# A change to a kernel

A Trainium2 kernel in raw Bass. Each change is traced through the code before it is run; then its result is given, and at the end why.

## The inputs

From the reference program:

~~~python
kernel_name = 'mk_vit_tower_postln_d1_tok_img768_r4_f451af'
~~~

The reference program's inputs, by name, type and shape:

~~~text
x: float32 [64, 3, 112, 112]
L0_tok_offset_w: float32 [512, 3, 16, 16]
L0_tok_offset_b: float32 [512]
L0_tok_dconv_w: float32 [192, 3, 16, 16]
L0_tok_bn_gamma: float32 [192]
L0_tok_bn_beta: float32 [192]
L0_attn_Wq: float32 [192, 192]
L0_attn_bq: float32 [192]
L0_attn_Wk: float32 [192, 192]
L0_attn_bk: float32 [192]
L0_attn_Wv: float32 [192, 192]
L0_attn_bv: float32 [192]
L0_attn_Wo: float32 [192, 192]
L0_attn_bo: float32 [192]
L0_attn_lambda_q1: float32 [16]
L0_attn_lambda_k1: float32 [16]
L0_attn_lambda_q2: float32 [16]
L0_attn_lambda_k2: float32 [16]
L0_attn_norm_weight: float32 [32]
L0_ffn_router_w: float32 [8, 192]
L0_ffn_probe_w: float32 [24, 192]
L0_ffn_router_emb: float32 [8, 24]
L0_ffn_fatigue: float32 [8]
L0_ffn_energy: float32 [8]
L0_ffn_w_fast1: float32 [8, 192, 768]
L0_ffn_w_slow1: float32 [8, 192, 768]
L0_ffn_h_fast1: float32 [8, 192, 768]
L0_ffn_m_gate1: float32 [8]
L0_ffn_b1: float32 [8, 768]
L0_ffn_w_fast2: float32 [8, 768, 192]
L0_ffn_w_slow2: float32 [8, 768, 192]
L0_ffn_h_fast2: float32 [8, 768, 192]
L0_ffn_m_gate2: float32 [8]
L0_ffn_b2: float32 [8, 192]
~~~

## The kernel

This version passes the check below. Parts that the changes do not touch are left out, as marked.

~~~python
from contextlib import ExitStack
import concourse.bass as bass
from concourse import mybir
F32 = mybir.dt.float32
I32 = mybir.dt.int32
U32 = mybir.dt.uint32
ALU = mybir.AluOpType
ACT = mybir.ActivationFunctionType
AX = mybir.AxisListType
B, C, IMG = 64, 3, 112
PT = 16
NP = IMG // PT
K = PT * PT
O = 192
HO = O // 2
BG = 16
STR = NP * BG
G = B // BG
U = G * NP
N = NP * NP
T = B * N
# ... lines 22 to 25 left out
SCALE = HD ** -0.5
LAMBDA_INIT = 0.8
E, H, DR = 8, 768, 24
RC = 2 * E + DR
RT = 128
TILES = -(-(2 * T) // RT) + E - 1
SLOTS = TILES * RT
YRING = 8
PICKED = 21
AGGREGATED = 50
R = 2
TAPS = 2 * R + 1
XR, XC = PT + 2 * R, IMG + 2 * R
# ... lines 39 to 47 stand in the diff
    return bass.AP(tensor=view.tensor, offset=view.offset + offset, ap=[list(view.ap[0])] + [list(d) for d in dims])
def tokenizer(nc, d, YT, dwT, far, ident, ones):
    with ExitStack() as ctx:
        def sb(name, shape, dt=F32):
            return ctx.enter_context(nc.sbuf_tensor(name, shape, dt))
        def sem(name):
            return ctx.enter_context(nc.semaphore(name))
        def ps(name, banks):
            return ctx.enter_context(nc.psum_tensor(name, [128, banks * 512], F32))
        xs = [sb(f"xs{s}", [STR, C, XR, XC]) for s in range(2)]
# ... lines 58 to 64 stand in the diff
        off = [sb(f"off{s}", [STR, 2, K]) for s in range(2)]
        owT = sb("owT", [128, BLK, 2, K])
# ... lines 67 to 73 stand in the diff
        psT = ps("psT", 2)
        psO = ps("psO", 1)
        psS = [ps(f"psS{s}", 2) for s in range(2)]
        psY = ps("psY", 1)
        w_in = sem("w_in")
        w_turned = sem("w_turned")
        w_copied = sem("w_copied")
        consts = sem("consts")
        halo_zero = sem("halo_zero")
        xs_in = [sem(f"xs_in{s}") for s in range(2)]
        patch_ready = sem("patch_ready")
        patch_free = sem("patch_free")
# ... lines 86 to 91 left out
        hats_ready = sem("hats_ready")
        wts_ready = sem("wts_ready")
        wts_free = sem("wts_free")
        prod_dve = sem("prod_dve")
        prod_pool = sem("prod_pool")
        prod_free = sem("prod_free")
        summed = sem("summed")
        smp_ready = sem("smp_ready")
        y_done = sem("y_done")
        y_ready = sem("y_ready")
        checked = sem("checked")
        worst_ready = sem("worst_ready")
        worst_summed = sem("worst_summed")
        far_ready = sem("far_ready")
        def block_cols(psum, blk, rows=128, cols=STR):
            at = blk * STR if blk < 4 else 512 + (blk - 4) * STR
            return psum[0:rows, at:at + cols]
# ... lines 109 to 114 stand in the diff
            pixels = strided(view, (c * XR + i) * XC + pw * PT, [[1, TAPS], [XC, PT], [1, PT]])
            shape = "p j (r w) -> p j r w"
            return eng.tensor_tensor(prods[n % PRING][:, :, :].rearrange(shape, r=PT), pixels,
                                     wts[i][:, :, :].rearrange(shape, r=PT), ALU.mult)
        with nc.Block() as block:
            @block.sync
            def _(sp):
                for t in range(4):
                    raw = bass.AP(tensor=prods[t][:, :, :].tensor, offset=0, ap=[[TAPS * K, STR], [1, C * K]])
                    sp.dma_start(raw, d["offset_w"].rearrange("o c h w -> o (c h w)")[t * STR:(t + 1) * STR, :]).then_inc(w_in, 16)
                raw = bass.AP(tensor=prods[4][:, :, :].tensor, offset=0, ap=[[TAPS * K, 64], [1, C * K]])
                sp.dma_start(raw, d["offset_w"].rearrange("o c h w -> o (c h w)")[4 * STR:512, :]).then_inc(w_in, 16)
                for t in range(2):
                    raw = bass.AP(tensor=wts[t][:, :, :].tensor, offset=0, ap=[[TAPS * K, HO], [1, C * K]])
                    sp.dma_start(raw, d["dconv_w"].rearrange("o c h w -> o (c h w)")[t * HO:(t + 1) * HO, :]).then_inc(w_in, 16)
                sp.dma_start(obias[:, :], d["offset_b"].rearrange("(a n) -> a n", a=1)).then_inc(w_in, 16)
                def load_strips(g):
                    s = g % 2
                    images = d["x"][g * BG:(g + 1) * BG]
                    if g < 2:
                        sp.wait_ge(halo_zero, g + 1)
                    else:
                        done = (g - 1) * NP
# ... lines 138 to 140 left out
                    for q in range(NP):
                        r0, r1 = max(q * PT - R, 0), min((q + 1) * PT + R, IMG)
                        top = r0 - (q * PT - R)
                        for c in range(C):
                            sp.dma_start(xs[s][q * BG:(q + 1) * BG, c, top:top + r1 - r0, R:R + IMG],
# ... lines 146 to 148 left out
                for u in range(U):
                    sp.wait_ge(off_ready, u + 1)
                    sp.dma_start(d["off_all"][u // NP, :, u % NP, :], off[u % 2][:, :, :].rearrange("p a k -> p (a k)"))\
                        .then_inc(off_stored[u % 2], 16)
                    if u % NP == 2 and NP < u < (G - 1) * NP:
                        load_strips(u // NP + 1)
                for s in range(2):
                    sp.wait_ge(off_stored[s], 16 * (U // 2))
            @block.gpsimd
            def _(pool):
                pool.memset(ident[:, :], 0.0).then_inc(consts, 1)
                pool.memset(ones[:, :], 1.0).then_inc(consts, 1)
                pool.memset(tapb[:, 0:1], float(R))
                pool.memset(reach[:, :], -2.0 * R)
                for j in range(1, TAPS):
                    last = pool.memset(tapb[:, j:j + 1], float(R - j))
# ... lines 165 to 169 left out
                with pool.Fori(0, 2) as it:
                    for k in range(U // 2):
                        s, slot = k % 2, (k // NP) % 2
                        if k % NP == 0:
                            pool.wait_ge(xs_in[slot], (it + 1) * (16 * XDMA))
                        pool.wait_ge(hats_ready, it * (U // 2) + (k + 1))
                        n = 0
                        for i in range(TAPS):
                            pool.wait_ge(wts_free, it * (TAPS * U // 2) + (TAPS * k + i + 1))
                            pool.tensor_tensor(wts[i][:, :, :],
                                               strided(hats[s][:, :, :, :], i * K, [[0, TAPS], [1, K]]),
                                               hats[s][:, 1, :, :], ALU.mult).then_inc(wts_ready, 1)
                            for c in range(C):
# ... lines 183 to 189 stand in the diff
                for s in range(2):
                    dve.memset(xs[s][:, :, :, 0:R], 0.0)
                    dve.memset(xs[s][:, :, :, XC - R:XC], 0.0)
                    dve.memset(xs[s][0:BG, :, 0:R, R:R + IMG], 0.0)
                    dve.memset(xs[s][STR - BG:STR, :, XR - R:XR, R:R + IMG], 0.0).then_inc(halo_zero, 1)
                dve.memset(YT[:, :, T:TP], 0.0)
                with dve.Fori(0, 2) as it:
                    for k in range(U // 2):
                        g2, pw = divmod(k, NP)
                        if pw == 0:
                            dve.wait_ge(xs_in[g2], (it + 1) * (16 * XDMA))
                        for n in DVE_PRODS:
                            if n % C == 0 or n == DVE_PRODS[0]:
# ... lines 203 to 215 stand in the diff
                dve.tensor_scalar(far[:, :], psT[0:1, 0:1], 0.0, None, ALU.is_gt).then_inc(far_ready, 1)
                dve.wait_ge(far_ready, 1)
            @block.scalar
            def _(act):
                for blk in range(BLK):
                    act.wait_ge(w_turned, blk + 1)
                    act.activation(owT[:, blk, :, :].rearrange("p t k -> p k t"),
                                   (psO if blk % 2 == 0 else psY)[:, 0:512].rearrange("p (k t) -> p k t", t=2),
                                   ACT.Copy).then_inc(w_copied, 1)
                for t in range(3):
                    act.wait_ge(w_turned, BLK + t + 1)
                    act.activation(dwT[:, 2 * t:2 * t + 2, :],
                                   (psO if t % 2 == 0 else psY)[:, 0:2 * O].rearrange("p (b o) -> p b o", b=2),
                                   ACT.Copy).then_inc(w_copied, 1)
                def copy_patch(u):
                    g, pw = divmod(u, NP)
                    act.wait_ge(xs_in[g % 2], 16 * XDMA * (g // 2 + 1))
                    act.wait_ge(patch_free, u + 1)
                    act.activation(patch[u % 2][:, :, :].rearrange("p c (r w) -> p c r w", r=PT),
                                   xs[g % 2][:, :, R:R + PT, R + pw * PT:R + (pw + 1) * PT],
                                   ACT.Copy).then_inc(patch_ready, 1)
                def copy_xT(u):
                    act.wait_ge(turned, u + 1)
                    if u >= 2:
                        act.wait_ge(offs_done, u - 1)
                    for view, a, b in two_banks(psT):
                        last = act.activation(xT[u % 2][:, a:b, :], view, ACT.Copy)
                    last.then_inc(xT_ready, 1)
                def copy_off(u):
                    act.wait_ge(offs_done, u + 1)
                    if u >= 2:
                        act.wait_ge(off_stored[u % 2], 16 * (u // 2))
# ... lines 248 to 267 stand in the diff
                        act.wait_ge(y_done, u - 1)
# ... lines 269 to 274 stand in the diff
                for u in range(2):
                    copy_xT(u)
                    copy_off(u)
# ... lines 278 to 293 stand in the diff
                pe.wait_ge(w_in, 16 * 8)
                for blk in range(BLK):
                    if blk >= 2:
                        pe.wait_ge(w_copied, blk - 1)
                    for t in range(5):
                        rows = STR if t < 4 else 64
                        raw = bass.AP(tensor=prods[t][:, :, :].tensor, offset=blk * 128, ap=[[TAPS * K, rows], [1, 128]])
                        last = pe.transpose((psO if blk % 2 == 0 else psY)[:, t * STR:t * STR + rows], raw,
                                            ident[0:rows, 0:rows])
                    last.then_inc(w_turned, 1)
                for t in range(3):
                    pe.wait_ge(w_copied, BLK - 1 + t)
                    for b in range(2):
                        for h in range(2):
                            raw = bass.AP(tensor=wts[h][:, :, :].tensor, offset=(2 * t + b) * 128,
                                          ap=[[TAPS * K, HO], [1, 128]])
                            last = pe.transpose((psO if t % 2 == 0 else psY)[:, b * O + h * HO:b * O + (h + 1) * HO],
# ... lines 311 to 314 left out
                pe.sem_inc(wts_free, TAPS)
                pe.sem_inc(prod_free, PRING)
                def turn_patch(u, s, first=False):
# ... lines 318 to 320 left out
                    for blk in range(BLK):
                        c, h = divmod(blk, 2)
                        last = pe.transpose(block_cols(psT, blk), patch[s][:, c, h * 128:(h + 1) * 128],
                                            ident[0:STR, 0:STR])
                    last.then_inc(turned, 1)
                    pe.wait_ge(turned, u + 1)
                    pe.sem_inc(patch_free, 1)
                def offsets(u, s, first=False):
                    pe.wait_ge(xT_ready, u + 1)
                    if not first:
                        pe.wait_ge(off_ready, u)
                    pe.matmul(psO[0:STR, :], ones[0:1, 0:STR], obias[:, :].rearrange("p (k t) -> p t k", t=2),
                              start=True, stop=False)
                    for blk in range(BLK):
                        last = pe.matmul(psO[0:STR, :], xT[s][:, blk, :],
# ... lines 336 to 347 stand in the diff
                                blk = 2 * c + h
                                last = pe.matmul(block_cols(psS[s], blk), prods[n % PRING][:, j, h * 128:(h + 1) * 128],
                                                 ident[0:STR, 0:STR], is_transpose=True,
                                                 start=(i == 0 and j == 0 and blk in (0, 4)),
                                                 stop=(i == TAPS - 1 and j == TAPS - 1), skip_group_check=True)
                                if j == TAPS - 1 and h == 0 and c == C - 1:
                                    last.then_inc(wts_free, 1)
# ... lines 355 to 392 stand in the diff
    with ExitStack() as ctx:
        def sb(name, shape, dt=F32):
            return ctx.enter_context(nc.sbuf_tensor(name, shape, dt))
        def sem(name):
            return ctx.enter_context(nc.semaphore(name))
        image = sb("image", [STR, IMG * IMG])
        off = sb("far_off", [STR, NP, 2, K])
        pos = sb("pos", [STR, 2, NP, K])
        base_i = sb("base_i", [STR, 2, NP, K], I32)
        strip_i = sb("strip_i", [STR, 1], I32)
        strip_y = sb("strip_y", [STR, 1])
        base = sb("base", [STR, 2, NP, K])
        tap = sb("tap", [STR, 2])
        dist = sb("far_dist", [STR, NP * K])
        row_w = sb("row_w", [STR, NP * K])
        tap_w = sb("tap_w", [STR, NP * K])
        smp = [sb(f"smp{c}", [STR, NP * K]) for c in range(C)]
        smpT = sb("far_smpT", [128, BLK, STR])
        psT = ctx.enter_context(nc.psum_tensor("far_psT", [128, 1024], F32))
        psY = ctx.enter_context(nc.psum_tensor("far_psY", [128, 512], F32))
# ... lines 413 to 421 left out
        y_done = sem("far_y_done")
        y_ready = sem("far_y_ready")
        def is_far(eng):
            return eng.value_load(far[0:1, 0:1], min_val=0, max_val=1) > 0
        with nc.Block() as block:
            @block.sync
            def _(sp):
                with sp.If(is_far(sp)):
                    for g in range(G):
                        if g >= 1:
                            sp.wait_ge(off_read, g)
                        sp.dma_start(off[:, :, :, :].rearrange("p w a k -> p (w a k)"),
                                     d["off_all"][g].rearrange("p w k -> p (w k)")).then_inc(off_in, 16)
                        for c in range(C):
                            if g + c >= 1:
                                sp.wait_ge(image_read, g * C + c)
                            for q in range(NP):
                                sp.dma_start(image[q * BG:(q + 1) * BG, :],
                                             d["x"][g * BG:(g + 1) * BG, c].rearrange("b h w -> b (h w)"))\
                                    .then_inc(image_in, 16)
            @block.gpsimd
            def _(pool):
                with pool.If(is_far(pool)):
                    pool.iota(strip_i[:, :], pattern=[[0, 1]], base=0, channel_multiplier=1)
                    pool.iota(base_i[:, 0, :, :], pattern=[[0, NP], [1, PT], [0, PT]], base=0, channel_multiplier=0)
                    pool.iota(base_i[:, 1, :, :], pattern=[[PT, NP], [0, PT], [1, PT]], base=0,
                              channel_multiplier=0).then_inc(grid, 1)
            @block.vector
            def _(dve):
                with dve.If(is_far(dve)):
# ... lines 452 to 460 left out
                    with dve.Fori(0, G) as g:
                        dve.wait_ge(off_in, (g + 1) * 16)
                        dve.tensor_tensor(pos[:, :, :, :], base[:, :, :, :],
                                          off[:, :, :, :].rearrange("p w a k -> p a w k"), ALU.add).then_inc(off_read, 1)
                        for c in range(C):
                            dve.wait_ge(image_in, g * (16 * NP * C) + 16 * NP * (c + 1))
# ... lines 467 to 469 left out
                            with dve.Fori(0, FAR_ROWS) as y:
# ... lines 471 to 473 left out
                                dve.scalar_tensor_tensor(out=dist[:, :], in0=tap_w[:, :], scalar=-1.0,
                                                         in1=tap_w[:, :], op0=ALU.mult, op1=ALU.max)
                                dve.drain()
                                dve.tensor_scalar(dist[:, :], dist[:, :], -1.0, 1.0, ALU.mult, ALU.add)
                                dve.memset(tap[:, 1:2], 0.0)
                                dve.drain()
                                dve.tensor_scalar(row_w[:, :], dist[:, :], 0.0, None, ALU.max)
                                dve.drain()
                                with dve.Fori(0, FAR_COLS) as x:
# ... lines 483 to 485 left out
                                    dve.scalar_tensor_tensor(out=dist[:, :], in0=tap_w[:, :], scalar=-1.0,
                                                             in1=tap_w[:, :], op0=ALU.mult, op1=ALU.max)
                                    dve.drain()
                                    dve.tensor_scalar(dist[:, :], dist[:, :], -1.0, 1.0, ALU.mult, ALU.add)
                                    dve.tensor_scalar(tap[:, 1:2], tap[:, 1:2], 1.0, None, ALU.add)
                                    dve.drain()
                                    dve.scalar_tensor_tensor(out=tap_w[:, :], in0=dist[:, :], scalar=0.0,
                                                             in1=row_w[:, :], op0=ALU.max, op1=ALU.mult)
                                    dve.drain()
                                    dve.scalar_tensor_tensor(out=smp[c][:, :], in0=tap_w[:, :],
                                                             scalar=image[:, bass.ds(y * IMG + x, 1)],
# ... lines 497 to 502 left out
                        for pw in range(NP):
                            dve.wait_ge(y_done, g * NP + (pw + 1))
                            place = YT[:, :, bass.ds(g * (BG * N), BG * N)]\
                                .rearrange("c h (b q w) -> c h q b w", b=BG, q=NP)[:, :, :, :, pw]
                            dve.tensor_scalar(place, psY[0:HO, 0:2 * STR].rearrange("c (h q b) -> c h q b", h=2, q=NP),
                                              1.0, None, ALU.mult).then_inc(y_ready, 1)
            @block.scalar
            def _(act):
                with act.If(is_far(act)):
                    with act.Fori(0, U) as u:
                        act.wait_ge(turned, u + 1)
                        for a, b, at in ((0, 4, 0), (4, 6, 512)):
                            last = act.activation(smpT[:, a:b, :], psT[:, at:at + (b - a) * STR]
                                                  .rearrange("p (b t) -> p b t", t=STR), ACT.Copy)
                        last.then_inc(smpT_ready, 1)
            @block.tensor
            def _(pe):
                with pe.If(is_far(pe)):
                    pe.sem_inc(y_ready, 1)
                    with pe.Fori(0, G) as g:
                        pe.wait_ge(group_ready, g + 1)
                        for pw in range(NP):
                            pe.wait_ge(y_ready, g * NP + (pw + 1))
                            for blk in range(BLK):
                                c, h = divmod(blk, 2)
                                at = blk * STR if blk < 4 else 512 + (blk - 4) * STR
                                last = pe.transpose(psT[:, at:at + STR],
                                                    smp[c][:, pw * K + h * 128:pw * K + (h + 1) * 128],
                                                    ident[0:STR, 0:STR])
                            last.then_inc(turned, 1)
                            pe.wait_ge(smpT_ready, g * NP + (pw + 1))
                            for h in range(2):
                                for blk in range(BLK):
                                    last = pe.matmul(psY[0:HO, h * STR:(h + 1) * STR], dwT[:, blk, h * HO:(h + 1) * HO],
                                                     smpT[:, blk, :], start=(blk == 0), stop=(blk == BLK - 1))
                            last.then_inc(y_done, 1)
def batch_norm(nc, d, YT, HT):
    with ExitStack() as ctx:
        def sb(name, shape, dt=F32):
            return ctx.enter_context(nc.sbuf_tensor(name, shape, dt))
        def sem(name):
            return ctx.enter_context(nc.semaphore(name))
        gb = sb("bn_gb", [HO, 2, 2])
        st = sb("bn_st", [HO, 2, NP, 6])
# ... lines 547 to 554 left out
        with nc.Block() as block:
# ... lines 556 to 561 left out
            def _(dve):
                for h in range(2):
                    for q in range(NP):
                        last = dve.bn_stats(st[:, h, q, :], YT[:, h, q * (T // NP):(q + 1) * (T // NP)])
# ... lines 566 to 582 left out
            def _(act):
# ... lines 584 to 586 left out
                for h in range(2):
                    act.activation(HT[:, h, 0:T], YT[:, h, 0:T], ACT.Gelu, bias=aff[:, 1, h:h + 1],
                                   scale=aff[:, 0, h:h + 1]).then_inc(h_ready, 1)
def attention(nc, d, HT, OUTS, SSQ, W1, W2, ident, ones):
    with ExitStack() as ctx:
        def sb(name, shape, dt=F32):
            return ctx.enter_context(nc.sbuf_tensor(name, shape, dt))
        def sem(name):
            return ctx.enter_context(nc.semaphore(name))
        def ps(name, banks):
            return ctx.enter_context(nc.psum_tensor(name, [128, banks * 512], F32))
# ... lines 598 to 611 left out
        kT = [sb(f"kT{s}", [HO, 2, 2, N]) for s in range(2)]
        kx = [sb(f"kx{s}", [HO, 2, 2, 6, N]) for s in range(2)]
# ... lines 614 to 617 left out
        ex = [sb(f"ex{s}", [128, 12, N]) for s in range(2)]
# ... lines 619 to 666 left out
        def paired(psum):
            return psum[:, :].rearrange("p (b c) -> p b c", b=2)[:, :, 0:6 * N].rearrange("p b (h k) -> p b h k", k=N)
        def by_head(tile):
            return strided(tile[:, :], 0, [[6, 2], [1, 6], [0, N]])
        def head_order(psum):
            return psum[:, :].rearrange("p (g c) -> p g c", g=2)[:, :, 0:O // 2].rearrange("p g (f v) -> p f g v", f=3)
        with nc.Block() as block:
            @block.sync
            def _(sp):
# ... lines 676 to 688 left out
                sp.dma_start(d["xg"].rearrange("(p t) o -> p t o", p=128), strided(zero[:, :], 0, [[0, TILES], [1, O]]))\
                    .then_inc(slots_zero, 16)
                with sp.Fori(0, E) as e:
                    for n in range(2):
                        sp.wait_ge(stage_free, e * 2 + (n + 1))
                        for t, w in enumerate(("w_fast", "w_slow", "h_fast")):
                            src = d[w + "12"[n]].rearrange("e r c -> (e r) c")
                            if n == 0:
                                sp.dma_start(stage[t][0:HO, :].rearrange("c (k h) -> c k h", k=2),
                                             src[bass.ds(e * O, O), :].rearrange("(k c) h -> c k h", k=2))\
                                    .then_inc(stage_in, 16)
                            else:
                                sp.dma_start(stage[t][:, 0:H // 128 * O].rearrange("p (b o) -> p b o", o=O),
                                             src[bass.ds(e * H, H), :].rearrange("(b p) o -> p b o", p=128))\
# ... lines 703 to 706 left out
            def _(pool):
# ... lines 708 to 715 left out
                def window(m, s):
                    pool.wait_ge(hp_free, m + 1)
                    view = HT[:, :, bass.ds(m * (2 * N), N + 64)]
                    pool.tensor_copy(hp[s][:, :, :].rearrange("c h (i t) -> c h i t", i=2),
                                     bass.AP(tensor=view.tensor, offset=view.offset,
                                             ap=[list(view.ap[0]), [TP, 2], [N, 2], [1, 64]])).then_inc(hp_ready, 1)
                def spread_keys(m, s, first=False):
# ... lines 723 to 725 left out
                    for h in range(2):
                        last = pool.tensor_tensor(kx[s][:, h, :, :, :],
                                                  strided(kT[s][:, :, :, :], h * 2 * N, [[N, 2], [0, 6], [1, N]]),
                                                  strided(head_mask[:, :], 0, [[0, 2], [1, 6], [0, N]]), ALU.mult)
# ... lines 730 to 732 left out
                def put_together(e, n, part):
# ... lines 734 to 736 left out
                    dst = W[0:rows, bass.ds(e * width + at, size)]
                    gate = gates[0:rows, n, bass.ds(e, 1)]
# ... lines 739 to 741 left out
                    pool.tensor_tensor(slow, slow, bass.AP(tensor=gate.tensor, offset=gate.offset,
# ... lines 743 to 768 left out
            def _(dve):
                dve.memset(zero[:, :], 0.0).then_inc(zero_ready, 1)
                for s in range(2):
                    last = dve.memset(pm[s][:, :, :, N:64], 0.0)
# ... lines 773 to 786 left out
                def values(m, s, first=False):
# ... lines 788 to 790 left out
                    dve.tensor_tensor(vals[s][:, :, :], psV[:, 0:O].rearrange("p (i v) -> p i v", i=2),
                                      strided(bv_all[:, :], 0, [[0, 2], [1, O // 2]]), ALU.add).then_inc(v_ready, 1)
                def softmax(m, s, first=False):
# ... lines 794 to 809 left out
                    for b in range(2):
                        last = dve.tensor_tensor(pm[s][:, :, 3 * b:3 * b + 3, 0:N].rearrange("p m e k -> p e m k"),
                                                 ex[s][:, 6 * b:6 * b + 6, :].rearrange("p (e m) k -> p e m k", m=2),
                                                 strided(coef[s][:, :], 6 * b, [[2, 3], [1, 2], [0, N]]), ALU.mult)
                    last.then_inc(pm_ready, 1)
                def outputs(m, s):
                    dve.wait_ge(sq_ready, m + 1)
                    dve.tensor_scalar(OUTS[:, bass.ds(m * O, O)].rearrange("p (f g v) -> p f g v", f=3, g=2), head_order(psX),
# ... lines 818 to 821 left out
                    dve.tensor_scalar(SSQ[:, bass.ds(m * 6, 6)], ssq[s][:, :], 1.0, None, ALU.mult)
# ... lines 823 to 840 left out
            def _(act):
# ... lines 842 to 844 left out
                def queries_keys(m, s, first=False):
# ... lines 846 to 848 left out
                    for h in range(2):
                        last = act.activation(qT[s][:, h, :], psP[0:HO, h * 128:(h + 1) * 128], ACT.Identity,
                                              bias=q_bias[:, h:h + 1], scale=SCALE)
# ... lines 852 to 854 left out
                    for h in range(2):
                        last = act.activation(kT[s][:, h, :, :],
                                              psP[0:HO, 256 + h * 128:384 + h * 128].rearrange("c (i t) -> c i t", i=2)
                                              [:, :, 0:N], ACT.Identity, bias=qk_bias[:, 1, h:h + 1])
# ... lines 859 to 862 left out
                def differences(m, s, first=False):
# ... lines 864 to 866 left out
                    act.activation(dT[s][:, :, :].rearrange("p f q -> p (f q)"), psD[:, 0:3 * 128],
                                   ACT.Copy).then_inc(dT_ready, 1)
# ... lines 869 to 889 left out
            def _(pe):
                pe.sem_inc(hp_free, 2)
                pe.wait_ge(lam_ready, 3)
                pe.matmul(psD[:, 0:6], ones[0:1, 0:128], neg_lam[:, 0:1].to_broadcast([1, 6]), start=True, stop=True)
                pe.matmul(psD[:, 8:8 + 2 * E], ones[0:1, 0:128], gates_row[:, :, :].rearrange("p a e -> p (a e)"),
                          start=True, stop=True)
                bv_view = bv_row[:, :].rearrange("p (f g v) -> p g f v", g=2, v=2 * HD)
                for g in range(2):
                    last = pe.matmul(psX[64 * g:64 * g + 64, 0:O // 2], ones[0:1, 0:64], bv_view[:, g, :, :],
# ... lines 899 to 901 left out
                def project(m, s, first=False):
                    pe.wait_ge(hp_ready, m + 1)
                    if not first:
                        pe.wait_ge(k_ready, m)
                    for n in range(2):
                        for h in range(2):
                            at = n * 256 + h * 128
                            for k in range(2):
                                last = pe.matmul(psP[0:HO, at:at + 128], wqkv[:, n, k, h * HO:(h + 1) * HO],
                                                 hp[s][:, k, :], start=(k == 0), stop=(k == 1))
                    last.then_inc(qk_done, 1)
                    if not first:
                        pe.wait_ge(v_ready, m)
                    for i in range(2):
                        for g in range(2):
                            for k in range(2):
                                rhs = wqkv[:, 2, k, :].rearrange("c (f g v) -> c g f v", g=2, v=2 * HD)[:, g, :, :]
                                last = pe.matmul(psV[64 * g:64 * g + 64, i * HO:(i + 1) * HO],
                                                 hp[s][:, k, 64 * i:64 * i + 64], rhs, start=(k == 0), stop=(k == 1))
                    last.then_inc(v_done, 1)
                    pe.wait_ge(v_done, m + 1)
                    pe.sem_inc(hp_free, 1)
                def scores(m, s, first=False):
# ... lines 925 to 928 left out
                    for i in range(2):
                        for h in range(2):
                            last = pe.matmul(psA[64 * i:64 * i + 64, h * 512:h * 512 + 6 * N],
# ... lines 932 to 945 left out
                def weigh_values(m, s, first=False):
# ... lines 947 to 952 left out
                    for i in range(2):
                        for f in range(3):
                            for g in range(2):
                                last = pe.matmul(psX[64 * i:64 * i + 64, g * 512 + f * 2 * HD:g * 512 + (f + 1) * 2 * HD],
                                                 dT[s][64 * g:64 * g + N, f, 64 * i:64 * i + 64],
                                                 vals[s][64 * g:64 * g + N, i, f * 2 * HD:(f + 1) * 2 * HD],
                                                 start=True, stop=True)
                    last.then_inc(av_done, 1)
                project(0, 0, first=True)
                scores(0, 0, first=True)
                project(1, 1)
                turn_maps(0, 0, first=True)
                scores(1, 1)
                project(2, 0)
                weigh_values(0, 0, first=True)
                with pe.Fori(0, PAIRS // 2 - 2) as t:
                    for e in range(2):
# ... lines 970 to 972 left out
                        project(m + 2, s)
                        weigh_values(m, s)
                for m in range(PAIRS - 3, PAIRS):
# ... lines 976 to 978 left out
                    if m + 2 < PAIRS:
                        project(m + 2, m % 2)
                    weigh_values(m, m % 2)
def mix(nc, d, HT, H2, SSQ, RL, ident, ones):
    with ExitStack() as ctx:
        def sb(name, shape, dt=F32):
            return ctx.enter_context(nc.sbuf_tensor(name, shape, dt))
        def sem(name):
            return ctx.enter_context(nc.semaphore(name))
        def ps(name, banks):
            return ctx.enter_context(nc.psum_tensor(name, [128, banks * 512], F32))
# ... lines 990 to 1004 left out
        pw = sb("pw", [DR, O])
# ... lines 1006 to 1037 left out
        with nc.Block() as block:
            @block.sync
            def _(sp):
# ... lines 1041 to 1045 left out
                sp.dma_start(pw[:, :], d["probe_w"]).then_inc(w_in, 16)
# ... lines 1047 to 1050 left out
            def _(pool):
                def window(m, s, first=False):
                    if not first:
                        pool.wait_ge(mixed, m - 1)
                    view = HT[:, :, bass.ds(m * (2 * N), N + 64)]
                    pool.tensor_copy(hw[s][:, :, :].rearrange("c h (i t) -> c h i t", i=2),
                                     bass.AP(tensor=view.tensor, offset=view.offset,
                                             ap=[list(view.ap[0]), [TP, 2], [N, 2], [1, 64]])).then_inc(hw_ready, 1)
# ... lines 1059 to 1064 left out
            def _(dve):
# ... lines 1066 to 1093 left out
                def normed(m, s, first=False):
                    if not first:
                        dve.wait_ge(o_turned, m - 1)
                    factor = rms[:, bass.ds(m * 6, 6)]
                    dve.tensor_tensor(on[s][:, :].rearrange("p (e v) -> p e v", e=6),
                                      H2[:, bass.ds(m * O, O)].rearrange("p (e v) -> p e v", e=6),
                                      bass.AP(tensor=factor.tensor, offset=factor.offset,
                                              ap=[list(factor.ap[0]), [1, 6], [0, 2 * HD]]), ALU.mult)\
                        .then_inc(on_ready, 1)
                def keep(m, s):
                    dve.wait_ge(mixed, m + 1)
                    dve.tensor_scalar(H2[:, bass.ds(m * O, O)], psM[:, 0:O], 1.0, None, ALU.mult).then_inc(x_ready, 1)
# ... lines 1106 to 1124 left out
                def layer_norm(m, s, first=False):
                    if not first:
                        dve.wait_ge(hn_turned, m - 1)
                    dve.tensor_scalar(hn[s][:, :], H2[:, bass.ds(m * O, O)], mv_flat[:, bass.ds(m * 2, 1)],
                                      rstd[:, bass.ds(m, 1)], ALU.subtract, ALU.mult).then_inc(hn_ready, 1)
                    dve.wait_ge(hn_ready, m + 1)
                    dve.tensor_scalar(H2[:, bass.ds(m * O, O)], hn[s][:, :], 1.0, None, ALU.mult)
                def keep_router(m, s):
                    dve.wait_ge(routed, m + 1)
                    dve.tensor_scalar(RL[:, bass.ds(m * RC, RC)], psR[:, 0:RC], 1.0, None, ALU.mult).then_inc(rl_ready, 1)
# ... lines 1135 to 1143 left out
            def _(act):
                act.wait_ge(eps_ready, 1)
                act.activation(rms[:, :], SSQ[:, :], ACT.Sqrt, bias=eps[:, 0:1], scale=1.0 / (2 * HD)).then_inc(rooted, 1)
                act.wait_ge(step, 3)
                act.activation(gain[:, 1:2], gain[:, 0:1], ACT.Sqrt).then_inc(rooted, 1)
                def copy_oT(m, s, first=False):
# ... lines 1150 to 1152 left out
                    act.activation(oT[s][:, :, :].rearrange("c k t -> c (k t)"), psO[0:HO, 0:256],
                                   ACT.Copy).then_inc(oT_ready, 1)
# ... lines 1155 to 1160 left out
                act.activation(dev[:, :], mv[:, :, 1], ACT.Sqrt, bias=eps[:, 0:1]).then_inc(rooted, 1)
                def copy_hnT(m, s, first=False):
# ... lines 1163 to 1165 left out
                    act.activation(hnT[s][:, :, :].rearrange("c k t -> c (k t)"), psO[0:HO, 0:256],
                                   ACT.Copy).then_inc(hnT_ready, 1)
# ... lines 1168 to 1173 left out
            def _(pe):
# ... lines 1175 to 1177 left out
                pe.matmul(psH[0:E, 0:O], embT[:, :], pw[:, :], start=True, stop=True).then_inc(turned, 1)
                pe.wait_ge(step, 12)
                for k in range(2):
                    for at, rows, w in ((0, E, rw), (E, E, align), (2 * E, DR, pw)):
# ... lines 1182 to 1192 left out
                def project(m, s, first=False):
                    pe.wait_ge(oT_ready, m + 1)
                    pe.wait_ge(hw_ready, m + 1)
                    if not first:
                        pe.wait_ge(x_ready, m)
                    for h in range(2):
                        half = slice(h * HO, (h + 1) * HO)
                        pe.matmul(psM[:, half], ones[0:1, 0:128], bo_row[:, half], start=True, stop=False)
                        for k in range(2):
                            pe.matmul(psM[:, half], oT[s][:, k, :], wo[:, k, half], start=False, stop=False)
                        last = pe.matmul(psM[:, half], hw[s][:, h, :], ident[0:HO, 0:HO], start=False, stop=True)
                    last.then_inc(mixed, 1)
                turn(on, 0, on_ready, o_turned, oT_ready, 0, first=True)
                turn(on, 1, on_ready, o_turned, oT_ready, 1)
                project(0, 0, first=True)
                with pe.Fori(0, PAIRS // 2 - 1) as t:
                    for e in range(2):
                        turn(on, e, on_ready, o_turned, oT_ready, t * 2 + (e + 2))
                        project(t * 2 + (e + 1), 1 - e)
# ... lines 1212 to 1230 left out
def experts(nc, d, out, H2, W1, W2, RL, ident, ones):
    with ExitStack() as ctx:
        def sb(name, shape, dt=F32):
            return ctx.enter_context(nc.sbuf_tensor(name, shape, dt))
        def sem(name):
            return ctx.enter_context(nc.semaphore(name))
        def ps(name, banks):
            return ctx.enter_context(nc.psum_tensor(name, [128, banks * 512], F32))
# ... lines 1239 to 1279 left out
        psY = ps("f_psY", 1)
# ... lines 1281 to 1297 left out
        y_done = sem("f_y_done")
# ... lines 1299 to 1305 left out
        with nc.Block() as block:
# ... lines 1307 to 1330 left out
            def _(dve):
# ... lines 1332 to 1377 left out
                for n in range(5):
                    dst, reach = run[n % 2], 1 << n
# ... lines 1380 to 1388 left out
                for n in range(3):
                    dst, reach = ends[1 + n % 2], 1 << n
# ... lines 1391 to 1418 left out
                def keep(j, s, first=False):
                    dve.wait_ge(y_done, j + 1)
                    if not first:
                        dve.wait_ge(y_stored[s], stored_so_far(j, s))
                    dve.tensor_scalar(yg[s][:, :], psY[:, 0:O], 1.0, None, ALU.mult).then_inc(yg_ready, 1)
# ... lines 1424 to 1460 left out
            def _(act):
# ... lines 1462 to 1465 left out
                def copy_xgT(j, s, first=False):
# ... lines 1467 to 1469 left out
                    act.activation(xgT[s][0:HO, :, :].rearrange("c k t -> c (k t)"), psT[0:HO, 0:2 * RT],
                                   ACT.Copy).then_inc(xgT_ready, 1)
                def square(j, s, first=False):
                    act.wait_ge(hid_turned, j + 1)
                    if not first:
                        act.wait_ge(y_done, j - 1)
# ... lines 1476 to 1491 left out
                act.activation(dev[:, :], mv[:, :, 1], ACT.Sqrt, bias=eps[:, 0:1]).then_inc(rooted, 1)
            @block.tensor
            def _(pe):
# ... lines 1495 to 1498 left out
                pe.matmul(psC[:, 512:512 + PAIRS * E], ones[:, :], flat, start=True, stop=True).then_inc(counted, 1)
# ... lines 1500 to 1529 left out
                def narrow(j, s, first=False):
# ... lines 1531 to 1539 left out
                    last.then_inc(y_done, 1)
# ... lines 1541 to 1562 left out
            def _(sp):
                sp.dma_start(b2_row[:, :], d["b2"].rearrange("(a e) o -> a (e o)", a=1)).then_inc(b2_in, 16)
                sp.wait_ge(scattered, 16 * 2 * PAIRS)
                def load(j, s, first=False):
                    if not first:
                        sp.wait_ge(xg_turned, j - 1)
                    sp.dma_start(xg[s][:, :], d["xg"][bass.ds(j * RT, RT), :]).then_inc(xg_in[s], 16)
                def store(j, s):
                    sp.wait_ge(yg_ready, j + 1)
                    sp.dma_start(d["yg"][bass.ds(j * RT, RT), :], yg[s][:, :]).then_inc(y_stored[s], 16)
# ... lines 1573 to 1591 left out
def vit_kernel(nc, d, out):
# ... lines 1593 to 1595 left out
    with ExitStack() as ctx:
        def sb(name, shape):
            return ctx.enter_context(nc.sbuf_tensor(name, shape, F32))
        ident = sb("ident", [128, 128])
        ones = sb("ones", [128, 128])
# ... lines 1601 to 1631 left out
~~~

## The check

Each version is built for the chip and then run in the instruction-level simulator with its race detector on. The run must end, and the outputs must be finite and agree with the reference within bounds. A version can fail by a data race, a semaphore race, a deadlock, NaN or inf, wrong values, a read of memory that it has not written, or a refusal by the build. The simulator fills memory that was never written with NaN and refuses most reads of bytes that still belong to an earlier tile. The race detector takes semaphore waits and drains, with what follows from them, as order. Queue order serves between TensorE's matmuls and transposes, except in the row-tile case below; on another engine it does not order a compute instruction's write after an earlier compute instruction's read, whatever the distance. It also counts as data races, when nothing orders them, two engines on one PSUM bank and 32-partition quadrant, reads included; two matmuls from different row tiles of one tiling mode into one bank and quadrant; and two Pool instructions in which different Q7 cores both read or both write the same 16 partitions, the cores being counted from each operand's start partition. A wait on an engine's compute instruction covers its earlier compute instructions. Most reads of SBUF or PSUM bytes last written under another tensor's name are refused, padding included.

## Change 1, to the kernel above

~~~diff
--- before.py
+++ after.py
@@ -39,9 +39,10 @@
 FAR_ROWS = FAR_COLS = IMG
 BLK = 2 * C
 NPROD = TAPS * C
-PRING = 5
+PRING = 8
 POOL_PRODS = (6, 13)
 DVE_PRODS = tuple(n for n in range(NPROD) if n not in POOL_PRODS)
+BUNCH = (5, 12)
 NDVE, NPOOL = len(DVE_PRODS), len(POOL_PRODS)
 XDMA = NP * C
 def strided(view, offset, dims):
@@ -58,7 +59,6 @@
         prods = [sb(f"prod{s}", [STR, TAPS, K]) for s in range(PRING)]
         wts = [sb(f"wts{i}", [STR, TAPS, K]) for i in range(TAPS)]
         hats = [sb(f"hats{s}", [STR, 2, TAPS, K]) for s in range(2)]
-        dist = sb("dist", [STR, 2, TAPS, K])
         patch = [sb(f"patch{s}", [STR, C, K]) for s in range(2)]
         xT = [sb(f"xT{s}", [128, BLK, STR]) for s in range(2)]
         smpT = [sb(f"smpT{s}", [128, BLK, STR]) for s in range(2)]
@@ -67,7 +67,7 @@
         obias = sb("obias", [1, 2 * K])
         tapb = sb("tapb", [STR, TAPS])
         reach = sb("reach", [STR, 1])
-        beyond = sb("beyond", [STR, 2, 2, K])
+        beyond = sb("beyond", [STR, 2, 2, K], mybir.dt.bfloat16)
         excess = sb("excess", [STR, U])
         worst = sb("worst", [STR, 1])
         ow_raw = [prods[t][:, :, :] for t in range(4)]
@@ -109,6 +109,8 @@
         def two_banks(psum):
             return ((psum[:, 0:4 * STR].rearrange("p (b t) -> p b t", b=4), 0, 4),
                     (psum[:, 512:512 + 2 * STR].rearrange("p (b t) -> p b t", b=2), 4, 6))
+        def frees_before(n):
+            return n + 1 if n >= PRING else n + 1 + 2 * PRING - NPROD if n + PRING < NPROD else 1
         def product(eng, n, pw, slot):
             i, c = divmod(n, C)
             view = xs[slot][:, :, :, :]
@@ -183,7 +185,9 @@
                                 n = C * i + c
                                 if n in POOL_PRODS:
                                     pool.wait_ge(wts_ready, it * (TAPS * U // 2) + (TAPS * k + i + 1))
-                                    pool.wait_ge(prod_free, it * (NPROD * U // 2) + (NPROD * k + n + 1))
+                                    pool.wait_ge(prod_free, it * (NPROD * U // 2) + (NPROD * k + frees_before(n)))
+                                    if n + PRING == NPROD - 1:
+                                        pool.wait_ge(summed, it * (U // 2) + k)
                                     product(pool, n, k % NP, slot).then_inc(prod_pool, 1)
             @block.vector
             def _(dve):
@@ -203,13 +207,10 @@
                                 dve.wait_ge(wts_ready, it * (TAPS * U // 2) + (TAPS * k + n // C + 1))
                             elif (n - 1) in POOL_PRODS and (n - 1) % C == 0:
                                 dve.wait_ge(wts_ready, it * (TAPS * U // 2) + (TAPS * k + n // C + 1))
-                            dve.wait_ge(prod_free, it * (NPROD * U // 2) + (NPROD * k + n + 1))
+                            dve.wait_ge(prod_free, it * (NPROD * U // 2) + (NPROD * k + frees_before(n)))
+                            if n + PRING == NPROD - 1:
+                                dve.wait_ge(summed, it * (U // 2) + k)
                             product(dve, n, pw, g2).then_inc(prod_dve, 1)
-                        dve.wait_ge(y_done, it * (U // 2) + (k + 1))
-                        place = YT[:, :, bass.ds(it * (2 * BG * N) + (g2 * BG * N), BG * N)]\
-                            .rearrange("c h (b q w) -> c h q b w", b=BG, q=NP)[:, :, :, :, pw]
-                        dve.tensor_scalar(place, psY[0:HO, 0:2 * STR].rearrange("c (h q b) -> c h q b", h=2, q=NP),
-                                          1.0, None, ALU.mult).then_inc(y_ready, 1)
                 dve.wait_ge(checked, U)
                 dve.tensor_reduce(worst[:, :], excess[:, :], AX.X, ALU.max).then_inc(worst_ready, 1)
                 dve.wait_ge(worst_summed, 1)
@@ -248,20 +249,22 @@
                     act.activation(off[u % 2][:, :, :].rearrange("p a k -> p (a k)"), psO[0:STR, :],
                                    ACT.Copy).then_inc(off_ready, 1)
                 def make_hats(u):
+                    s = u % 2
                     act.wait_ge(off_ready, u + 1)
-                    if u >= 1:
-                        act.wait_ge(hats_ready, u)
-                        act.wait_ge(checked, u)
+                    if u >= 2:
+                        act.wait_ge(wts_ready, TAPS * (u - 1))
                     for j in range(TAPS):
-                        last = act.activation(dist[:, :, j, :], off[u % 2][:, :, :], ACT.Abs, bias=tapb[:, j:j + 1])
+                        last = act.activation(hats[s][:, :, j, :], off[s][:, :, :], ACT.Abs, bias=tapb[:, j:j + 1])
                     last.then_inc(dist_ready, 1)
                     act.wait_ge(dist_ready, u + 1)
-                    if u >= 2:
-                        act.wait_ge(wts_ready, TAPS * (u - 1))
-                    act.activation(hats[u % 2][:, :, :, :], dist[:, :, :, :], ACT.Relu, bias=ones[0:STR, 0:1],
+                    if u >= 1:
+                        act.wait_ge(checked, u)
+                    act.activation(beyond[:, :, :, :],
+                                   strided(hats[s][:, :, :, :], 0, [[TAPS * K, 2], [(TAPS - 1) * K, 2], [1, K]]),
+                                   ACT.Relu, bias=reach[:, 0:1], accum_out=excess[:, u:u + 1]).then_inc(checked, 1)
+                    act.wait_ge(checked, u + 1)
+                    act.activation(hats[s][:, :, :, :], hats[s][:, :, :, :], ACT.Relu, bias=ones[0:STR, 0:1],
                                    scale=-1.0).then_inc(hats_ready, 1)
-                    act.activation(beyond[:, :, :, :], strided(dist[:, :, :, :], 0, [[TAPS * K, 2], [(TAPS - 1) * K, 2], [1, K]]), ACT.Relu, bias=reach[:, 0:1],
-                                   accum_out=excess[:, u:u + 1]).then_inc(checked, 1)
                 def copy_sampled(u):
                     act.wait_ge(summed, u + 1)
                     if u >= 2:
@@ -269,6 +272,13 @@
                     for view, a, b in two_banks(psS[u % 2]):
                         last = act.activation(smpT[u % 2][:, a:b, :], view, ACT.Copy)
                     last.then_inc(smp_ready, 1)
+                def copy_y(u):
+                    g, pw = divmod(u, NP)
+                    act.wait_ge(y_done, u + 1)
+                    place = YT[:, :, g * BG * N:(g + 1) * BG * N]\
+                        .rearrange("c h (b q w) -> c h q b w", b=BG, q=NP)[:, :, :, :, pw]
+                    act.activation(place, psY[0:HO, 0:2 * STR].rearrange("c (h q b) -> c h q b", h=2, q=NP),
+                                   ACT.Copy).then_inc(y_ready, 1)
                 act.wait_ge(consts, 4)
                 copy_patch(0)
                 copy_patch(1)
@@ -278,16 +288,19 @@
                     make_hats(u)
                 copy_patch(2)
                 copy_xT(2)
+                copy_patch(3)
                 for u in range(U):
-                    if u + 3 < U:
-                        copy_patch(u + 3)
-                    copy_sampled(u)
                     if u + 2 < U:
                         copy_off(u + 2)
+                        make_hats(u + 2)
+                    if u >= 1:
+                        copy_y(u - 1)
                     if u + 3 < U:
                         copy_xT(u + 3)
-                    if u + 2 < U:
-                        make_hats(u + 2)
+                    if u + 4 < U:
+                        copy_patch(u + 4)
+                    copy_sampled(u)
+                copy_y(U - 1)
             @block.tensor
             def _(pe):
                 pe.wait_ge(consts, 4)
@@ -336,12 +349,16 @@
                                          owT[:, blk, :, :].rearrange("p a k -> p (a k)"),
                                          start=False, stop=(blk == BLK - 1))
                     last.then_inc(offs_done, 1)
-                def sum_taps(u, s):
-                    for n in range(NPROD):
+                def sum_taps(u, s, products, bunch):
+                    bunched = 0
+                    for n in (bunch,) + tuple(products):
                         if n in POOL_PRODS:
                             pe.wait_ge(prod_pool, u * NPOOL + (POOL_PRODS.index(n) + 1))
                         else:
                             pe.wait_ge(prod_dve, u * NDVE + (DVE_PRODS.index(n) + 1))
+                        if n == bunch and bunched < 1:
+                            bunched += 1
+                            continue
                         i, c = divmod(n, C)
                         for j in range(TAPS):
                             for h in range(2):
@@ -355,38 +372,41 @@
                                 if n == NPROD - 1 and j == TAPS - 2 and h == 1:
                                     last.then_inc(prod_free, 1)
                         last.then_inc(summed if n == NPROD - 1 else prod_free, 1)
-                def project(u, s, first=False):
+                def project(u, s):
                     pe.wait_ge(smp_ready, u + 1)
-                    if not first:
-                        pe.wait_ge(y_ready, u)
+                    pe.wait_ge(y_ready, u)
                     for h in range(2):
                         for blk in range(BLK):
                             last = pe.matmul(psY[0:HO, h * STR:(h + 1) * STR], dwT[:, blk, h * HO:(h + 1) * HO],
                                              smpT[s][:, blk, :], start=(blk == 0), stop=(blk == BLK - 1))
                     last.then_inc(y_done, 1)
+                half = NPROD // 2 + 1
                 turn_patch(0, 0, first=True)
                 offsets(0, 0, first=True)
                 turn_patch(1, 1)
                 offsets(1, 1)
                 turn_patch(2, 0)
-                sum_taps(0, 0)
+                sum_taps(0, 0, range(half), BUNCH[0])
                 offsets(2, 0)
                 turn_patch(3, 1)
-                project(0, 0, first=True)
+                sum_taps(0, 0, range(half, NPROD), BUNCH[1])
                 with pe.Fori(0, (U - 4) // 2) as m:
                     for e in range(1, 3):
                         u, s = m * 2 + e, e % 2
-                        sum_taps(u, s)
+                        sum_taps(u, s, range(half), BUNCH[0])
                         offsets(u + 2, s)
+                        project(u - 1, 1 - s)
                         turn_patch(u + 3, 1 - s)
-                        project(u, s)
+                        sum_taps(u, s, range(half, NPROD), BUNCH[1])
                 for u in range(U - 3, U):
-                    sum_taps(u, u % 2)
+                    sum_taps(u, u % 2, range(half), BUNCH[0])
                     if u + 2 < U:
                         offsets(u + 2, u % 2)
+                    project(u - 1, (u - 1) % 2)
                     if u + 3 < U:
                         turn_patch(u + 3, (u + 3) % 2)
-                    project(u, u % 2)
+                    sum_taps(u, u % 2, range(half, NPROD), BUNCH[1])
+                project(U - 1, (U - 1) % 2)
                 pe.wait_ge(worst_ready, 1)
                 pe.matmul(psT[0:1, 0:1], worst[:, 0:1], ones[0:STR, 0:1], start=True, stop=True).then_inc(worst_summed, 1)
 def far_taps(nc, d, YT, dwT, far, ident, ones):
~~~

### Trace

1. The diff, in order.
   - Constants: PRING goes from 5 to 8, and BUNCH = (5, 12) is new.
   - Buffers: `dist` goes and `beyond` becomes bf16.
   - `frees_before` is new; the Pool and DVE waits on `prod_free` use it, with an added `summed` wait where n + PRING == NPROD - 1.
   - DVE loses its `y_done` wait and its psY-to-YT copy.
   - `make_hats` works in place in `hats`. `copy_y` on ACT takes over psY, YT and `y_ready`. ACT's loop is reordered.
   - `sum_taps` is split at half = 8 with an early bunch wait. `project` runs one patch later, in the middle of the next patch.

2. Space. NP = 7, K = 256, STR = 112, U = 28. Bytes per partition:
   - xs 2*27840 = 55680; prods 8*5120 = 40960; wts 25600; hats 20480; patch 6144; xT 5376; smpT 5376; off 4096; owT 12288; obias 2048; beyond 2048; small ones about 200. Sum about 180300.
   - Outer: ident and ones 1024, dwT 6*192*4 = 4608, YT 2*TP*4. The last window ends at 31*98+49+64 = 3151, so YT is about 25216 if TP is near that. Total near 211150.
   - The Trainium skill puts the usable size at about 208 KiB, which is 212992. About 1.8 KiB remains. The outer allocations are left out, so this rests on only the named tensors being live. PSUM is still 2+1+4+1 = 8 banks.

3. Does the ring arithmetic match slots `n % PRING`? PE starts with `pe.sem_inc(prod_free, PRING)`, so the value is 8 + finished products.
   - n = 8..14 wait for 15u+n+1, so finished is at least 15u+n-7: product n-8 of this patch is consumed. This is the slot's last user.
   - n = 0..6: the previous user is n+8 of patch u-1. The wait is 15u+n+2, so finished >= 15(u-1)+n+9, which includes n+8.
   - n = 7: slot 7 has no other user. The wait is 15u+1, so finished >= 15(u-1)+8, which includes 7.
   - At u = 0, n = 6 asks for 8, which is there; n = 8 asks for 9, after product 0.

   The raw weights in prods[0..4] are protected, since every first wait is at least 1 and the semaphore gets its 8 after the weight turns. Counts close.

4. Product 14 increments `prod_free` at `j == TAPS - 2 and h == 1`, before its last two transposes. Can its slot 6 be overwritten early? The next user is n = 6 of the next patch, a Pool product. There 6+8 == 14, so `pool.wait_ge(summed, it * (U // 2) + k)` asks for u, and `summed` is on the last transpose. The removed DVE wait on `y_done` had served this purpose. DVE's n = 14 needs finished >= 15u+7, hence Pool's product 6 consumed. Closed.

5. Does the early bunch wait starve PE? n = 5 has DVE index 5, so PE waits for 13u+6; DVE's n = 5 needs only products through 13 of patch u-1. n = 12 has index 11, so 13u+12; it needs product 4 of this patch, consumed in the first half. `wts[4]` needs the fifth free of patch u-1, on product 14. On the second visit `bunched < 1` is false, so n = 5 or 12 is really summed. range(8) and range(8, 15) cover all 15 once.

6. `make_hats`: do the Abs writes clobber hats that Pool still reads? `act.wait_ge(wts_ready, TAPS * (u - 1))` at u = 2 asks for 5, all weights of patch 0, the last reader of hats[0]. The wait now precedes the Abs writes. The checked Relu reads after `dist_ready` u+1, and `checked` u orders the reuse of `beyond`. The in-place Relu follows `checked` u+1, so the distances have been read; it reads and writes identical addresses. Pool waits `hats_ready`. `copy_off(u)` overwriting off[s] comes after `dist_ready` u-1, already waited for in `make_hats(u-2)`.

7. bf16 `beyond`: ScalarE writes bf16 to SBUF legally, and its contents are never read. `excess`, the accumulator output, stays fp32; the Trainium skill says the accumulator adds fp32 results. No low-precision accumulation appears.

8. psS reuse: `sum_taps` has no wait on `smp_ready`. Is psS[s] overwritten before its copy? At PE iteration u, `project(u - 1)` waits `smp_ready` >= u; sum_taps(u+1), the next writer of psS[(u-1)%2], comes after it on PE. For u = 1, sum_taps writes psS[1], fresh. At the tail u = 27 writes psS[1] after project(25) in iteration 26. The interleaved offsets, project and turn use psO, psY and psT, so no start flag clears psS bits. Closed.

9. psY: `project(u)` waits `y_ready` >= u, from copy_y(u-1), so no bank conflict. The first project asks for 0, trivially met. smpT[u%2] is rewritten after `y_done` >= u-1, which is project(u-2). The views in `copy_y` match at [96, 2, 7, 16]; ScalarE may read PSUM and write SBUF. DVE's memset of YT touches only T:TP.

10. Cycle check between ACT and PE.
   - Trip u = 0: copy_off(2) needs offsets(2), after the first half of sum(0), which needs only hats(0). offsets(2) needs copy_xT(2), issued before the loop. turn_patch(3) needs copy_patch(3), also before. copy_xT(3) needs turn 3; copy_sampled(0) needs the second half.
   - Trip u = 10: copy_off(12) needs offsets(12) in PE trip 10, which needs xT_ready 13 and off_ready 12, both from ACT trip 9. copy_y(9) needs project(9) in PE trip 10, which needs copy_sampled(9), ACT trip 9. copy_xT(13) follows turn 13; copy_patch(14) needs patch 12 freed and the strips of group 2. SP reaches that load after off_ready 10, which ACT gives in trip 7. Its exact waits are left out; `done` is 7 there, long past.
   - Tail: u = 27 does copy_y(26) and copy_sampled(27), then PE's project(27) with y_ready 27, then copy_y(27).

   Each wait points backward, so no cycle.

11. The last `copy_y(27)` has no later wait in its block, whereas DVE's last YT copy was covered by `dve.wait_ge(far_ready, 1)`. Does batch_norm's bn_stats race with it? That depends on what `nc.Block()` does at its end, which no printed line shows. far_taps similarly leaves its last DVE YT write to the block's end, although that branch may not run. This is the one open point.

12. Forecast: every ring count, bank reuse and wait cycle traced closes. The riskiest new access is Pool's write of slot 6 over product 14, closed by the `summed` wait. Residual doubt lies in the block's end after copy_y(27) and in the narrow space. The version is expected to pass.

Verdict before the run: it passes the check (chance of passing: 82 in 100).

### Result

The version passed the check.

## Why change 1 passed

A near version failed with a data race:

~~~text
RaceCondition: Single-core race (core 0)
WRITE(prod6) without proper synchronization with prior op READ(prod6) which is PE instruction #236, but this WRITE is only synchronized with PE instructions through #235.
Prior Instruction I-2760 :  PE Matmult out=[dt.float32@psS0_set+512:[[1024, 128], [1, 112]]] in=[dt.float32@ident_set:[[128, 112], [1, 112]], dt.float32@prod6_set+1024:[[1280, 112], [1, 128]]] start_tensor_calc=False stop_tensor_calc=True is_transpose=True tile_size=(128, 128) tile_position=(0, 0)  update:S[wts_free]++1
[cut]
~~~

From that version to this one:

~~~diff
--- before.py
+++ after.py
@@ -187,4 +187,6 @@
                                     pool.wait_ge(wts_ready, it * (TAPS * U // 2) + (TAPS * k + i + 1))
                                     pool.wait_ge(prod_free, it * (NPROD * U // 2) + (NPROD * k + frees_before(n)))
+                                    if n + PRING == NPROD - 1:
+                                        pool.wait_ge(summed, it * (U // 2) + k)
                                     product(pool, n, k % NP, slot).then_inc(prod_pool, 1)
             @block.vector
@@ -207,4 +209,6 @@
                                 dve.wait_ge(wts_ready, it * (TAPS * U // 2) + (TAPS * k + n // C + 1))
                             dve.wait_ge(prod_free, it * (NPROD * U // 2) + (NPROD * k + frees_before(n)))
+                            if n + PRING == NPROD - 1:
+                                dve.wait_ge(summed, it * (U // 2) + k)
                             product(dve, n, pw, g2).then_inc(prod_dve, 1)
                 dve.wait_ge(checked, U)
~~~

The easiest break is slot 6. Products 6 and 14 both use `prods[6]` under `PRING = 8`. Pool writes product 6 of patch u after `frees_before(6)` = 8, so it waits for `prod_free` at 15u+8. Less the 8 starting credits, that is 15u frees, the last from product 14 of patch u-1. That free sits at `j == TAPS - 2 and h == 1`, so two transposes, both with j = 4, still read the slot.

Without the added Pool wait, the near version failed there: `WRITE(prod6)` was synchronized only through #235, while #236 reads `prod6_set+1024`. Offset 1024 is 4*256, so j = 4, h = 0, and its `update:S[wts_free]++1` matches the code. `pool.wait_ge(summed, it * (U // 2) + k)` asks for u. `summed` is incremented by the last transpose of patch u-1, and a wait covers that engine's earlier instructions.

In the original kernel product 14 used slot 4, next written by DVE's product 4. DVE's end-of-patch `dve.wait_ge(y_done, ...)` ordered it, because the projection follows `smp_ready` and so `summed`. The change removed that wait. The rule is the check's: waits give order and an early free covers only what precedes it.

On a chip. No chip run of this version is shown, and a pass in the simulator leaves that open.

The trace in hindsight. The forecast was right. Step 4 decided it: it asked whether product 14's early free exposes slot 6, named Pool's product 6 as the next user, and closed it with `summed`, which the near version's message confirms. Step 3's ring counts and step 10's trips recount correctly. The pass settles, in the check, the two doubts left open: the SBUF fit of step 2 and, in step 11, the order after the last `copy_y(27)`. Step 2 rested on left-out outer allocations with `TP` inferred; step 10 left the strip load's exact waits unseen; step 3's claim that the credits follow the weight turns touches left-out lines.

To carry over. When a ring's size changes or a consumer-side wait is removed, find for each slot the next writer and its engine, and check whether the free it waits on is raised by the slot's last read or by an earlier one.
